# A change to a kernel

A Trainium2 kernel in raw Bass. Each change is traced through the code before it is run; then its result is given, and at the end why.

## The inputs

From the reference program:

~~~python
kernel_name = 'mk_recurrent_d1_jaxref_r8_ce7b84'
~~~

The reference program's inputs, by name, type and shape:

~~~text
L0_attn_x: float32 [8, 512, 128]
L0_attn_A: float32 [64, 64]
L0_attn_dt_A: float32 []
L0_attn_B_w: float32 [64, 128]
L0_attn_B_b: float32 [64]
L0_attn_C_w: float32 [64, 128]
L0_attn_C_b: float32 [64]
L0_attn_D_w: float32 [128, 64]
L0_attn_D_b: float32 [128]
L0_attn_conv_w: float32 [128, 1, 3]
L0_attn_conv_b: float32 [128]
L0_attn_gate_w: float32 [256, 128]
L0_attn_gate_b: float32 [256]
L0_attn_ln_in_g: float32 [128]
L0_attn_ln_in_b: float32 [128]
L0_attn_ln_st_g: float32 [64]
L0_attn_ln_st_b: float32 [64]
L0_ffn_ln_gamma: float32 [128]
L0_ffn_ln_beta: float32 [128]
L0_ffn_abel_w: float32 [128, 128]
L0_ffn_abel_b: float32 [128]
L0_ffn_moe_gate_w: float32 [128, 8]
L0_ffn_moe_gate_b: float32 [8]
L0_ffn_ew1: float32 [8, 128, 256]
L0_ffn_eb1: float32 [8, 256]
L0_ffn_ew2: float32 [8, 256, 128]
L0_ffn_eb2: float32 [8, 128]
L0_ffn_gens: float32 [3, 128, 128]
L0_ffn_gc_w: float32 [256, 1]
L0_ffn_gc_b: float32 [1]
~~~

## The kernel

This version passes the check below. Parts that the changes do not touch are left out, as marked.

~~~python
from contextlib import ExitStack
import concourse.bass as bass
from concourse import mybir
ALU = mybir.AluOpType
ACT = mybir.ActivationFunctionType
AX_X = mybir.AxisListType.X
F32 = mybir.dt.float32
BF16 = mybir.dt.bfloat16
I32 = mybir.dt.int32
P = 128
EPS = 1e-5
SCALE_STEPS = 5
# ... lines 13 to 16 left out
SEG = 16
# ... lines 18 to 20 left out
FIRST_STEP = 12
# ... lines 22 to 32 left out
def build(nc, I, out):
    NB, T, H = I["L0_attn_x"].shape
    S = I["L0_attn_A"].shape[0]
    E, _, F = I["L0_ffn_ew1"].shape
# ... lines 37 to 39 left out
    NS = NB * SUB
    L = T // SEG
# ... lines 42 to 53 left out
    with ExitStack() as ctx:
        sems = {}
        def sem(name):
            if name not in sems:
                sems[name] = ctx.enter_context(nc.semaphore(name))
            return sems[name]
        def sb(name, shape, dt=F32):
            return ctx.enter_context(nc.sbuf_tensor(name, shape, dt))
        banks = [ctx.enter_context(nc.psum_tensor(f"bank{i}", [P, 512], F32)) for i in range(8)]
        ident = sb("ident", [P, P])
        ones = sb("ones", [P, P])
# ... lines 65 to 67 left out
        earlier = sb("earlier", [P, P])
        restart = sb("restart", [P, E, 2, NS])
# ... lines 70 to 73 left out
        rank = sb("rank", [P, NS, E])
# ... lines 75 to 78 left out
        col = {n: cols[:, i:i + 1] for i, n in enumerate(names)}
        conv_w = cols[:, 10:13]
        conv_w1 = cols[:, 13:14]
# ... lines 82 to 96 left out
        xT = sb("xT", [P, NB, T])
        gi = sb("gi", [P, NB, T])
# ... lines 99 to 105 left out
        bias_all3 = sb("bias3", [P, 2, SUB, P], BF16)
        bias3 = bias_all3[0:3]
        D_b3, gate_b3 = (bias3[:, i].rearrange("a s h -> a (s h)") for i in range(2))
        ones_all3 = sb("ones3", [P, P], BF16)
# ... lines 110 to 112 left out
        mgb_all = bcast[:, 2 * P:2 * P + E]
        bias_src = sb("bias_src", [S, 2, P])
        bias_all = sb("bias_all", [P, 3, S])
# ... lines 116 to 118 left out
        B_wT = sb("B_wT", [P, S])
# ... lines 120 to 133 left out
        Mx = sb("Mx", [S, S])
        pick = sb("pick", [S, 2, P])
        Mrep = sb("Mrep", [P, 2, S])
        AbC = sb("AbC", [S, S])
# ... lines 138 to 140 left out
        X = sb("X", [P, NS, P])
# ... lines 142 to 144 left out
        xaT = sb("xaT", [P, NB, T])
        Dv = sb("Dv", [P, L, S])
# ... lines 147 to 178 left out
        N_W = 21
# ... lines 180 to 182 left out
        lg, oh1, oh2, rest = (records[:, i * NS * E:(i + 1) * NS * E].rearrange("p (q e) -> p q e", e=E) for i in range(4))
        hits, places = (records[:, i * NS * E:(i + 2) * NS * E].rearrange("p (e j q) -> p e j q", e=E, j=2) for i in (4, 6))
# ... lines 185 to 198 left out
        row_shift_i = sb("row_shift_i", [P, TILES], I32)
        token_rows_i = sb("token_rows_i", [P, TILES], I32)
# ... lines 201 to 210 stand in the diff
            def load(dst, src, name="weights_loaded"):
                sp.dma_start(dst, src).then_inc(sem(name), 16)
# ... lines 213 to 254 left out
            sp.wait_ge(sem("sort_tables"), 1)
            sp.wait_ge(sem("eb2_stored"), 16)
            sp.dma_start(experts[0:3, :, F + K * W + K:], eb2_parts.rearrange("e a w -> a e w")).then_inc(sem("eb2_stored"), 16)
        def front_gpsimd(pool):
# ... lines 259 to 296 left out
            pool.tensor_copy(row_number, iota_i[:, 0:NS].unsqueeze(2)).then_inc(sem("sort_tables"), 1)
# ... lines 298 to 317 left out
            t.then_inc(sem("bias3_ready"), 1)
            pool.wait_ge(sem("affine"), NB)
            pool.tensor_copy(xpad[:, L + 1, 0:P - 1], xpad[:, 1, 1:P]).then_inc(sem("edges"), 1)
            pool.wait_ge(sem("edges"), 1)
            pool.memset(xpad[:, L + 1, SEG - 1:P:SEG], 0.0).then_inc(sem("edges"), 1)
            pool.tensor_copy(xpad[:, 0, 1:P], xpad[:, L, 0:P - 1]).then_inc(sem("edges"), 1)
# ... lines 324 to 327 left out
            for j in range(2):
                pool.tensor_copy(eb2_part[:, j, 0:W], x).then_inc(sem("eb2_parts"), 1)
                pool.wait_ge(sem("eb2_parts"), 2 * j + 1)
                pool.tensor_tensor(eb2_rest[:, j], x, eb2_part[:, j, 0:W], ALU.subtract).then_inc(sem("eb2_parts"), 1)
                pool.wait_ge(sem("eb2_parts"), 2 * j + 2)
# ... lines 333 to 342 stand in the diff
            def ew2_transposes(q):
                if q == 0:
# ... lines 345 to 348 left out
            def gate_in(i):
                pe.wait_ge(sem("conv"), i + 1)
                if i < 2:
                    pe.wait_ge(sem("ew2T_copied"), i + 1)
# ... lines 353 to 372 stand in the diff
                for k in range(K):
                    t = pe.matmul(banks[1 + e % 2][:, k * W:(k + 1) * W], ew2T[:, e, k, :], Rall[:, :], start=True, stop=True)
                t.then_inc(sem("ew2_rotated"), 1)
            def router(n):
# ... lines 377 to 383 stand in the diff
                t.then_inc(sem("router"), 1)
            pe.wait_ge(sem("expm_loaded"), 48)
# ... lines 386 to 390 left out
            pe.matmul(banks[2][0:S, 0:1], ones[0:1, 0:S], dt_row, start=True, stop=True).then_inc(sem("expm_in"), 1)
            for k in range(TAYLOR - 1, 0, -1):
# ... lines 393 to 405 left out
                if k == 3:
                    pe.wait_ge(sem("weights_loaded"), 16 * N_W)
                    pe.transpose(banks[7][:, 464:464 + E], eb2[:, :], ident[0:E, 0:E])
                    pe.transpose(banks[7][:, 480:480 + E * K], eb1_rows[:, :], ident[0:E * K, 0:E * K])
# ... lines 410 to 422 stand in the diff
                pe.wait_ge(sem("squared_T"), k + 1)
# ... lines 424 to 426 left out
                for m in range(4):
# ... lines 428 to 488 stand in the diff
                part = slice(i * NS // 4, (i + 1) * NS // 4)
# ... lines 490 to 493 left out
            def affine(n):
                act.wait_ge(sem("zT"), n + 1)
# ... lines 496 to 502 stand in the diff
                act.activation(conv_tile(n), xpad[:, n * SUB + 1:(n + 1) * SUB + 1, :], ACT.Identity, bias=col["conv_b"], scale=conv_w1)\
                   .then_inc(sem("conv_centre"), 1)
            def gate(i):
                act.wait_ge(sem("gate_in"), i + 1)
                act.activation(gi[:, conv_order[i], :], banks[3 + i % 2][:, :], ACT.Tanh, scale=0.5, bias=half_gate_b).then_inc(sem("gate_read"), 1)
            def rotated_copy(e):
                act.wait_ge(sem("ew2_rotated"), e + 1)
                act.copy(experts[:, e, F:F + K * W], banks[1 + e % 2][:, 0:K * W]).then_inc(sem("ew2r_ready"), 1)
            act.wait_ge(sem("small_T"), 1)
            act.copy(gate_wT[:, :, :], banks[0][:, 0:2 * P].rearrange("p (j h) -> p j h", j=2))
            act.copy(B_wT[:, :], banks[0][:, 2 * P:2 * P + S]).then_inc(sem("small_copied"), 1)
# ... lines 514 to 517 left out
            act.copy(D_wT[S:P, 1, :], banks[0][S:P, 384:512]).then_inc(sem("small_copied"), 1)
# ... lines 519 to 522 left out
            act.activation(tmp, var, ACT.Sqrt, bias=eps_col[:, :]).then_inc(sem("std_ready"), 1)
            act.wait_ge(sem("var_ready"), 2)
            act.activation(tmp, tmp2, ACT.Sqrt, bias=eps_col[:, :]).then_inc(sem("std_ready"), 1)
# ... lines 526 to 530 left out
            act.copy(eb2T[:, :], banks[7][:, 464:464 + E]).then_inc(sem("rows_copied"), 1)
# ... lines 532 to 537 stand in the diff
                else:
# ... lines 539 to 578 stand in the diff
            steps = {"norm_step": 0, "matrix_step": 0, "routing_step": 0}
            def step(ins, name):
                steps[name] += 1
                ins.then_inc(sem(name), 1)
                dve.wait_ge(sem(name), steps[name])
# ... lines 584 to 589 left out
            def z_tile(n):
                for s in range(SUB):
                    q = n * SUB + s
                    t = dve.tensor_scalar(z_rows[:, q, :], X[:, q, :], rz[:, q:q + 1], nmz[:, q:q + 1], ALU.mult, ALU.add)
                t.then_inc(sem("z_ready"), 1)
            def conv(*tiles):
                for i in tiles:
                    n = conv_order[i]
                    dve.wait_ge(sem("conv_centre"), i + 1)
                    if n == NB - 1:
                        dve.wait_ge(sem("edges"), 2)
                    elif n == 0:
                        dve.wait_ge(sem("edges"), 4)
                    else:
                        dve.wait_ge(sem("affine"), n + 2)
                    o = conv_tile(n)
                    dve.scalar_tensor_tensor(out=o, in0=xpad[:, n * SUB:(n + 1) * SUB, :], scalar=conv_w[:, 0:1], in1=o, op0=ALU.mult, op1=ALU.add)\
                       .then_inc(sem("conv_before"), 1)
                for i in tiles:
                    n = conv_order[i]
                    o = conv_tile(n)
# ... lines 611 to 625 stand in the diff
                    dve.tensor_tensor(mean, st[:, :, 1], st[:, :, 4], ALU.add)
                    dve.tensor_tensor(tmp, st[:, :, 1], st[:, :, 4], ALU.subtract)
                    step(dve.tensor_tensor(var, st[:, :, 2], st[:, :, 5], ALU.add), "norm_step")
# ... lines 629 to 653 left out
            half = 0.5 ** SCALE_STEPS
# ... lines 655 to 658 left out
            dve.tensor_scalar(XT[0:S, 3, 0:S], banks[1][0:S, 384:384 + S], dt_col, half, ALU.mult, ALU.mult).then_inc(sem("expm_arg"), 1)
            dve.wait_ge(sem("expm_arg"), 1)
            dve.scalar_tensor_tensor(out=EX, in0=XE, scalar=1.0 / TAYLOR, in1=ident4, op0=ALU.mult, op1=ALU.add).then_inc(sem("taylor"), 1)
            for k in range(TAYLOR - 1, 0, -1):
# ... lines 663 to 665 left out
                elif k >= 3:
                    norm_statistics(5 - k)
                elif k == 2:
# ... lines 669 to 742 stand in the diff
            step(dve.tensor_reduce(rows_e, totals, AX_X, ALU.add), "routing_step")
            step(dve.tensor_scalar(tiles_e, rows_e, 1.0 / ROWS, 0.498, ALU.mult, ALU.add), "routing_step")
            step(dve.tensor_scalar(tiles_e, tiles_e, 8388608.0, None, ALU.add), "routing_step")
            step(dve.tensor_scalar(tiles_e, tiles_e, -8388608.0, None, ALU.add), "routing_step")
            step(dve.tensor_tensor_scan(ends_e.rearrange("p h e -> p (h e)"), restart_e[:, :, :].rearrange("p h e -> p (h e)"),
                                        tiles_e.rearrange("p h e -> p (h e)"), 0.0, ALU.mult, ALU.add), "routing_step")
            step(dve.tensor_tensor(first_e, ends_e, tiles_e, ALU.subtract), "routing_step")
            step(dve.tensor_scalar(first_e, first_e, float(ROWS), -1.0, ALU.mult, ALU.add), "routing_step")
            step(dve.tensor_tensor(last_e[:, 0], first_e, totals[:, :, :, 0], ALU.add), "routing_step")
            dve.tensor_tensor(last_e[:, 1], first_e, rows_e, ALU.add)
            dve.tensor_tensor(shift_e[:, :, 0, :].rearrange("p e h -> p h e"), first_e, sums[:, :, :, 0], ALU.add)
            step(dve.tensor_tensor(shift_e[:, :, 1, :].rearrange("p e h -> p h e"), last_e[:, 0], sums[:, :, :, 1], ALU.add), "routing_step")
            all_places = places[:, :, :, :].rearrange("p e j (h q) -> p (e j h) q", h=HALVES)
            step(dve.tensor_tensor(all_places, all_places, shift_e[:, :, :, :].rearrange("p e j h -> p (e j h)").unsqueeze(2).broadcast_to([P, 2 * HALVES * E, Q]), ALU.add), "routing_step")
            for j, (one, chosen) in enumerate(((oh1, hits1), (oh2, hits2))):
                dve.tensor_tensor(one, places[:, :, j, :].rearrange("p e q -> p q e"), chosen, ALU.mult).then_inc(sem("own_place"), 1)
            for j, one in enumerate((oh1, oh2)):
                dve.wait_ge(sem("own_place"), j + 1)
# ... lines 761 to 770 stand in the diff
                                   tile_at[:, :, :].unsqueeze(3).broadcast_to([P, HALVES, HALF_TILES, E - 1]), ALU.is_le), "routing_step")
            step(dve.tensor_reduce(expert_f[:, :, :], past, AX_X, ALU.add), "routing_step")
            dve.tensor_copy(expert_of[:, :], expert_f[:, :, :].rearrange("p h t -> p (h t)")).then_inc(sem("tiles_known"), 1)
            for i in range(2):
                step(dve.tensor_tensor(beyond, last_e[:, i].unsqueeze(2).broadcast_to([P, HALVES, HALF_TILES, E]),
                                       slot_at[:, :, :].unsqueeze(3).broadcast_to([P, HALVES, HALF_TILES, E]), ALU.is_lt), "routing_step")
                step(dve.tensor_reduce(row_shift[:, i], beyond, AX_X, ALU.add), "routing_step")
# ... lines 778 to 795 stand in the diff
            cubic(dve, y_now, z_now, y_now, "root", 1, MAGIC_LINEAR, MAGIC_CONST)
# ... lines 797 to 810 left out
        start_now, new_old, kept_old, secant_x, secant_y = (starts[:, i] for i in range(5))
# ... lines 812 to 959 left out
        def vector_round(dve, r):
            def step(turn, count, prev, u, d):
                dve.wait_ge(sem("state"), turn)
                dve.transpose(wT[:, :], prev).then_inc(sem("state_T"), 1)
                exact_root(count, prev, rs[:, u:u + 1])
                dve.wait_ge(sem("product"), turn)
                dve.scalar_tensor_tensor(out=ring[:, u, :], in0=psY, scalar=rs[:, u:u + 1], in1=d, op0=ALU.mult, op1=ALU.add)\
                   .then_inc(sem("state"), 1)
# ... lines 968 to 993 left out
            dve.tensor_tensor(ring[:, 0, :], psY, Dv[:, 0, :], ALU.add).then_inc(sem("state"), 1)
            for k in range(1, UNROLL):
                if k == HALF:
                    dve.wait_ge(sem("stored"), r * (2 * L // HALF) + 4)
                step(at + k + 1, r * L + k, ring[:, k - 1, :], k, Dv[:, k, :])
            with dve.Fori(1, L // UNROLL) as j:
                for u in range(UNROLL):
                    if u % HALF == 0:
                        dve.wait_ge(sem("stored"), r * (2 * L // HALF) + j * 4 + 2 * (u // HALF) + 2)
                    dve.wait_ge(sem("state"), at + j * UNROLL + u + 1)
                    dve.tensor_copy(ends[:, :], Dv[:, ds(j * UNROLL + u, 1), :].squeeze(1)).then_inc(sem("d_copied"), 1)
                    dve.wait_ge(sem("d_copied"), r * (L - UNROLL) + (j - 1) * UNROLL + u + 1)
# ... lines 1006 to 1009 left out
            dve.tensor_scalar(ends[:, :], last, Rho[:, L:L + 1], None, ALU.mult).then_inc(sem("state_T"), 1)
            dve.wait_ge(sem("product"), at + PER)
            dve.wait_ge(sem("stored"), (r + 1) * (2 * L // HALF) + 2)
# ... lines 1013 to 1043 left out
        STEPS = (L - FIRST_STEP) + (ROUNDS - 1) * L
        def round_of(t):
            r, k = divmod(t + FIRST_STEP, L)
# ... lines 1047 to 1069 stand in the diff
            return banks[1 + g % 2][:, 0:F]
        def out_bank(g):
# ... lines 1072 to 1084 left out
        def factor_part(dve, n, part):
# ... lines 1086 to 1090 left out
            elif part == 1:
                dve.wait_ge(sem("factor"), factors_before(n) + 1)
                dve.tensor_reduce(u, products, AX_X, ALU.add).then_inc(sem("factor"), 1)
# ... lines 1094 to 1105 left out
        def value_part(dve, n, i):
            _, _, _, a, rest_g = factors(n)
# ... lines 1108 to 1127 left out
        def summed_part(dve, n, s):
            _, _, _, _, twice_g = factors(n)
# ... lines 1130 to 1172 left out
        def scalar_mix(act, n, t):
            _, u, th, _, _ = factors(n)
# ... lines 1175 to 1232 left out
        def state_affine(act, again, n):
            act.wait_ge(sem("cs_T"), NB * again + n + 1)
            act.activation(csT[:, 2 * n:2 * n + 2, :], bank_in[:, 0:2 * P].rearrange("p (k n) -> p k n", k=2), ACT.Identity,
                           scale=col["ln_st_g"], bias=col["ln_st_b"]).then_inc(sem("state_affine"), 1)
# ... lines 1237 to 1288 left out
        def summed_at(t):
            for n in range(SUMMED, NB):
                if 0 <= t - MIX_AT[n] < SUB:
                    return n, t - MIX_AT[n]
            return None
        def tail_at(t, first):
            n, off = divmod(t - LAST - first, SUB)
            return n if off == 0 and 0 <= n < NB else None
        with nc.Block() as block:
            @block.tensor
            def _(pe):
# ... lines 1300 to 1310 left out
                def abel_transposes(n):
                    pe.wait_ge(sem("abel"), n + 1)
                    pe.wait_ge(sem("gate"), n + 1)
# ... lines 1314 to 1317 left out
                def C_proj(n):
# ... lines 1319 to 1321 left out
                    pe.matmul(bank_side[:, :], C_wT[:, :, :].rearrange("p a n -> p (a n)"), xaT[:, n, :], start=True, stop=True).then_inc(sem("C_proj"), 1)
# ... lines 1323 to 1329 left out
                def layer1(g):
                    w, _, _, _ = record_of(g)
# ... lines 1332 to 1336 left out
                def layer2(g):
                    _, w, _, bias = record_of(g)
# ... lines 1339 to 1344 left out
                    pe.matmul(o, ones_all3[:, :], bias, start=False, stop=True).then_inc(sem("rows_done"), 1)
# ... lines 1346 to 1359 left out
                def keep_warm(times, bank):
                    for _ in range(times):
                        pe.matmul(banks[bank][:, :], ones_all3[:, :], bias_all3[:, 1].rearrange("p s h -> p (s h)"), start=True, stop=True)
                front_tensor(pe)
                pe.wait_ge(sem("eb2_copied"), 1)
                pe.wait_ge(sem("ew2r_ready"), E)
# ... lines 1366 to 1386 stand in the diff
                            rows_transpose(j)
                        if j >= 3:
                            layer2(j - 3)
                    if t in ABEL_AT:
# ... lines 1391 to 1414 left out
            def _(act):
                def C_rows(n):
                    act.wait_ge(sem("C_proj"), n + 1)
                    for a in range(2):
                        half = slice(a * S, (a + 1) * S)
# ... lines 1420 to 1422 left out
                def abel_gelu(n):
# ... lines 1424 to 1426 left out
                    act.activation(abel_now, bank_pre[:, :].rearrange("p (s h) -> p s h", s=SUB), ACT.Gelu, bias=abel_b_col).then_inc(sem("abel"), 1)
                def gate_tanh(n):
                    act.wait_ge(sem("gate_pre"), n + 1)
                    act.activation(gi[:, n, :], bank_side[:, :], ACT.Tanh, scale=0.5).then_inc(sem("gate"), 1)
                def abel_copies(n):
# ... lines 1432 to 1437 left out
                    act.activation(dot_h[:, q + 3:q + 4], bank_side[:, P:W], ACT.Identity, scale=0.5, bias=half_gc_b).then_inc(sem("abel_rows"), 1)
                def rows_transposed(g):
# ... lines 1440 to 1442 left out
                    act.activation(rows_T[:, g % 2, :], bank_in[:, 0:P], ACT.Identity, scale=col["ln_gamma"], bias=col["ln_beta"]).then_inc(sem("rows_T"), 1)
                def gelus(g):
                    _, _, bias, _ = record_of(g)
# ... lines 1446 to 1458 left out
                act.activation(neg_half[:, :], ident[:, :], ACT.Identity, scale=-0.5).then_inc(sem("neg_half"), 1)
                for t in range(STEPS + 12):
# ... lines 1461 to 1481 left out
                    n = tail_at(t, 6)
                    if n is not None:
                        state_affine(act, 0, n)
                fallback(act, None, scalar_redo)
# ... lines 1486 to 1491 stand in the diff
                    if n is not None:
                        scaled_by_C(dve, 0, n)
                    n = tail_at(t, 11)
                    if n is not None:
# ... lines 1496 to 1522 left out
            def _(pool):
# ... lines 1524 to 1564 left out
            def _(sp):
# ... lines 1566 to 1592 left out
                sp.wait_ge(sem("ew2r_ready"), E)
# ... lines 1594 to 1619 left out
def kernel(**inputs):
# ... lines 1621 to 1625 left out
    arrays, I = {}, {}
    for name in _INS:
# ... lines 1628 to 1631 left out
        I[name] = nc.dram_tensor(f"in_{name}", a.shape, _mybir.dt.from_np(a.dtype), kind="ExternalInput").ap()
# ... lines 1633 to 1636 left out
~~~

## The check

Each version is built for the chip and then run in the instruction-level simulator with its race detector on. The run must end, and the outputs must be finite and agree with the reference within bounds. A version can fail by a data race, a semaphore race, a deadlock, NaN or inf, wrong values, a read of memory that it has not written, or a refusal by the build. The simulator fills memory that was never written with NaN and refuses most reads of bytes that still belong to an earlier tile. The race detector takes semaphore waits and drains, with what follows from them, as order. Queue order serves between TensorE's matmuls and transposes, except in the row-tile case below; on another engine it does not order a compute instruction's write after an earlier compute instruction's read, whatever the distance. It also counts as data races, when nothing orders them, two engines on one PSUM bank and 32-partition quadrant, reads included; two matmuls from different row tiles of one tiling mode into one bank and quadrant; and two Pool instructions in which different Q7 cores both read or both write the same 16 partitions, the cores being counted from each operand's start partition. A wait on an engine's compute instruction covers its earlier compute instructions. Most reads of SBUF or PSUM bytes last written under another tensor's name are refused, padding included.

## Change 1, to the kernel above

~~~diff
--- before.py
+++ after.py
@@ -201,10 +201,28 @@
         top = sb("top", [P, 6, NS])
         m1, m2, r_1, r_2, tw, margin = (top[:, i, :] for i in range(6))
         w1, w2 = weights[:, :, 0], weights[:, :, 1]
-        conv_order = list(range(1, NB)) + [0]
-        group_order = [1, 2, 3, 0]
+        conv_order = list(range(1, NB - 1)) + [0, NB - 1]
+        group_order = [1, 2, 0, 3]
         def per_expert(ap):
             return ap.unsqueeze(2).broadcast_to([P, NS, E])
+        def B_bank(i):
+            return (banks[5], banks[3], banks[5], banks[4])[i]
+        def B_half(pe, i, half):
+            g = group_order[i]
+            for k in range(4 * half, 4 * half + 4):
+                x = gi[:, 2 * g + k // 4, (k % 4) * P:(k % 4 + 1) * P]
+                t = pe.matmul(B_bank(i)[:, k * S:(k + 1) * S], x, B_wT[:, :], start=True, stop=True)
+            if half:
+                t.then_inc(sem("B_proj"), 1)
+        def gated(dve, i):
+            n = conv_order[i]
+            dve.wait_ge(sem("gate_read"), i + 1)
+            dve.scalar_tensor_tensor(out=gi[:, n, :], in0=gi[:, n, :], scalar=1.0, in1=xaT[:, n, :], op0=ALU.add, op1=ALU.mult).then_inc(sem("gated"), 1)
+        def B_copy(dve, i):
+            g = group_order[i]
+            dve.wait_ge(sem("B_proj"), i + 1)
+            dve.tensor_tensor(Dv[:, g * 8:g * 8 + 8, :], B_bank(i)[:, :].rearrange("p (k n) -> p k n", n=S),
+                              bias_all[:, 2, :].unsqueeze(1).broadcast_to([P, 8, S]), ALU.add).then_inc(sem("B_copied"), 1)
         def conv_tile(n):
             return xaT[:, n, :].rearrange("p (k n) -> p k n", k=SUB)
         def front_sync(sp):
@@ -333,10 +351,16 @@
                 x = eb2_rest[:, j]
             pool.tensor_copy(eb2_part[:, 2, 0:W], x).then_inc(sem("eb2_parts"), 1)
         def front_tensor(pe):
+            def own_rows(n):
+                if n % 2:
+                    pe.wait_ge(sem("odd_rows"), n // 2 + 1)
+                else:
+                    pe.wait_ge(sem("even_rows"), n // 2 + 1)
             def z_transposes(n):
                 pe.wait_ge(sem("z_ready"), n + 1)
                 if n >= 2:
-                    pe.wait_ge(sem("zT_used"), n - 1)
+                    pe.wait_ge(sem("affine"), n - 1)
+                    own_rows(n - 2)
                 for s in range(SUB):
                     t = pe.transpose(banks[7 * (n % 2)][:, s * P:(s + 1) * P], z_rows[:, n * SUB + s, :], ident[:, :])
                 t.then_inc(sem("zT"), 1)
@@ -353,20 +377,19 @@
                 else:
                     pe.wait_ge(sem("gate_read"), i - 1)
                 pe.matmul(banks[3 + i % 2][:, :], gate_wT[:, 1, :], xaT[:, conv_order[i], :], start=True, stop=True).then_inc(sem("gate_in"), 1)
-            def tokens_product(bank, src, w, i, name):
-                g = group_order[i]
-                for k in range(8):
-                    x = src[:, 2 * g + k // 4, (k % 4) * P:(k % 4 + 1) * P]
-                    t = pe.matmul(banks[bank][:, k * S:(k + 1) * S], x, w, start=True, stop=True)
-                t.then_inc(sem(name), 1)
             def B_product(i):
-                pe.wait_ge(sem("gated"), min(2 * i + 3, NB))
-                if i >= 2:
-                    pe.wait_ge(sem("B_copied"), i - 1)
-                elif i == 0:
+                if i == 0:
+                    pe.wait_ge(sem("gated"), 3)
                     pe.wait_ge(sem("ew2T_copied"), 3)
                     pe.wait_ge(sem("B_centred"), 1)
-                tokens_product(5 * (1 - i % 2), gi, B_wT[:, :], i, "B_proj")
+                else:
+                    pe.wait_ge(sem("gated"), 5)
+                    pe.wait_ge(sem("gate_read"), NB - 1)
+                B_half(pe, i, 0)
+                B_half(pe, i, 1)
+            def keep_clock(times):
+                for _ in range(times):
+                    pe.matmul(banks[2][:, :], ones_all3[:, :], bias_all3[:, 1].rearrange("p s h -> p (s h)"), start=True, stop=True)
             def ew2_rotation(e):
                 if e >= 2:
                     pe.wait_ge(sem("ew2r_ready"), e - 1)
@@ -377,7 +400,7 @@
                 if n == 0:
                     pe.wait_ge(sem("small_loaded"), 32)
                     pe.wait_ge(sem("ew2T_copied"), 4)
-                pe.wait_ge(sem("zT_used"), n + 1)
+                own_rows(n)
                 for q in range(n * SUB, (n + 1) * SUB):
                     x = xT[:, n, (q % SUB) * P:(q % SUB + 1) * P]
                     t = pe.matmul(banks[6][:, q * E:(q + 1) * E], x, router_w[:, :], start=True, stop=True)
@@ -410,13 +433,15 @@
                     pe.matmul(banks[7][:, 0:2 * P], ones[0:1, :], gc_w_row, start=True, stop=True)
                     pe.matmul(banks[7][:, 2 * P:2 * P + E], ones[0:1, :], mgb_row, start=True, stop=True)
                     pe.matmul(banks[7][:, 2 * P + E:2 * P + E + 1], ones[0:1, :], gc_b_row, start=True, stop=True).then_inc(sem("rows_all"), 1)
+                if k == 1:
+                    pe.wait_ge(sem("small_copied"), 2)
+                    z_transposes(0)
             pe.wait_ge(sem("taylor"), TAYLOR)
             for m in range(4):
                 t = pe.transpose(banks[2][:, m * P:(m + 1) * P], EX[:, m, :], ident[:, :])
             t.then_inc(sem("exp_T"), 1)
-            pe.wait_ge(sem("small_copied"), 2)
-            z_transposes(0)
             pe.wait_ge(sem("rows_copied"), 1)
+            z_transposes(1)
             for k in range(SCALE_STEPS):
                 if k:
                     pe.wait_ge(sem("squared"), k)
@@ -428,61 +453,51 @@
                     t = pe.matmul(banks[2][:, m * P:(m + 1) * P], EX[:, m, :], ET[:, m, :], start=True, stop=True)
                 t.then_inc(sem("square_T"), 1)
                 if k < 3:
-                    z_transposes(2 * k + 1)
                     z_transposes(2 * k + 2)
+                    z_transposes(2 * k + 3)
+                if k == 0:
+                    router(0)
+                elif k < 3:
+                    router(2 * k - 1)
+                    router(2 * k)
                 elif k == 3:
-                    z_transposes(7)
-                else:
-                    gate_in(0)
-                if k == 1:
-                    router(0)
-                elif k >= 2:
-                    router(2 * k - 3)
-                    router(2 * k - 2)
+                    router(5)
+                    router(6)
+                    router(7)
             pe.wait_ge(sem("squared"), SCALE_STEPS)
             pe.wait_ge(sem("squared_T"), SCALE_STEPS + 1)
             pe.matmul(banks[1][:, 0:P], ET[:, 1, :], EX[:, 2, :], start=True, stop=True).then_inc(sem("rot"), 1)
-            gate_in(1)
-            router(NB - 1)
             pe.wait_ge(sem("rot_copied"), 1)
             pe.matmul(banks[1][:, P:2 * P], ET[:, 0, :], R23[:, :], start=True, stop=True).then_inc(sem("rot"), 1)
-            gate_in(2)
             pe.wait_ge(sem("scan_matrix"), 2)
-            pe.wait_ge(sem("zT_used"), NB)
+            pe.wait_ge(sem("affine"), NB)
             for i, m in enumerate((center, AbC)):
                 pe.matmul(banks[7][:, i * S:(i + 1) * S], bias_src[:, i, :], m[:, :], start=True, stop=True)
             for c in range(2):
                 t = pe.matmul(banks[7][:, 2 * S + c * S:2 * S + (c + 1) * S], pick[:, c, :], Mx[:, :], start=True, stop=True)
             t.then_inc(sem("scan_bias"), 1)
-            gate_in(3)
-            pe.wait_ge(sem("rot_copied"), 2)
             pe.wait_ge(sem("rot_copied"), 3)
             ew2_rotation(0)
             ew2_rotation(1)
-            gate_in(4)
-            ew2_rotation(2)
-            ew2_rotation(3)
-            gate_in(5)
-            ew2_rotation(4)
-            ew2_rotation(5)
-            gate_in(6)
-            ew2_rotation(6)
-            ew2_rotation(7)
             pe.wait_ge(sem("scan_biases"), 1)
             pe.matmul(banks[7][0:E, 256:256 + W], eb2T[:, :], Rall[:, :], start=True, stop=True).then_inc(sem("eb2_rotated"), 1)
-            gate_in(7)
-            B_product(0)
+            for e in range(2, E):
+                ew2_rotation(e)
+            pe.wait_ge(sem("ew2r_ready"), E)
+            pe.wait_ge(sem("bias3_ready"), 1)
+            keep_clock(6)
             pe.wait_ge(sem("counted"), 1)
             pe.wait_ge(sem("logits_read"), 1)
             pe.matmul(banks[6][:, 256:256 + 2 * HALVES * E], earlier[:, :], places[:, :, :, Q - 1:NS:Q], start=True, stop=True)
             pe.matmul(banks[6][:, 288:288 + 2 * HALVES * E], ones[:, :], places[:, :, :, Q - 1:NS:Q], start=True, stop=True).then_inc(sem("count_sums"), 1)
+            for i in range(NB):
+                gate_in(i)
+                keep_clock(2)
+            B_product(0)
             B_product(1)
-            B_product(2)
-            pe.wait_ge(sem("B_copied"), 1)
-            for k in range(8, 16):
-                t = pe.matmul(banks[1][:, 0:S], ones[:, :], Dv[:, k, :], start=(k == 8), stop=(k == 15))
-            t.then_inc(sem("drive_sum"), 1)
-            B_product(3)
+            keep_clock(4)
+            pe.wait_ge(sem("mean_drive"), 1)
+            pe.matmul(banks[1][:, 0:S], ones[:, :], new_old, start=True, stop=True).then_inc(sem("drive_sum"), 1)
         def front_scalar(act):
             xr = I["L0_attn_x"].rearrange("b (q k) h -> (b q) k h", k=L)
             for i in range(4):
@@ -496,7 +511,8 @@
                 z = banks[7 * (n % 2)][:, :]
                 act.activation(xpad[:, n * SUB + 1:(n + 1) * SUB + 1, :], z.rearrange("p (k n) -> p k n", k=SUB), ACT.Identity,
                                bias=col["ln_in_b"], scale=col["ln_in_g"]).then_inc(sem("affine"), 1)
-                act.activation(xT[:, n, :], z, ACT.Identity, bias=col["ln_beta"], scale=col["ln_gamma"]).then_inc(sem("zT_used"), 1)
+                if n % 2 == 0:
+                    act.activation(xT[:, n, :], z, ACT.Identity, bias=col["ln_beta"], scale=col["ln_gamma"]).then_inc(sem("even_rows"), 1)
             def conv_centre(i):
                 n = conv_order[i]
                 act.wait_ge(sem("affine"), n + 1)
@@ -532,6 +548,8 @@
             act.wait_ge(sem("rows_copied_a"), 1)
             act.mul(half_gc_b, bcast[:, 2 * P + E:2 * P + E + 1], 0.5)
             act.mul(half_gate_b, col["gate_b_in"], 0.5).then_inc(sem("half_biases"), 1)
+            act.wait_ge(sem("weights_loaded"), 16 * N_W)
+            affine(0)
             for k in range(SCALE_STEPS + 1):
                 if k == 0:
                     act.wait_ge(sem("exp_T"), 1)
@@ -539,40 +557,27 @@
                     act.wait_ge(sem("square_T"), k)
                 act.copy(ET[:, :, :], banks[2][:, :].rearrange("p (m n) -> p m n", m=4)).then_inc(sem("squared_T"), 1)
                 if k == 0:
-                    affine(0)
-                    act.wait_ge(sem("half_columns"), 1)
+                    affine(1)
                 elif k <= 3:
-                    affine(2 * k - 1)
                     affine(2 * k)
+                    affine(2 * k + 1)
                 elif k == 4:
-                    affine(7)
+                    act.wait_ge(sem("z_ready"), NB)
                     for i in range(3):
                         conv_centre(i)
-            for i in range(3, 6):
+            for i in range(3, NB):
                 conv_centre(i)
             act.wait_ge(sem("half_biases"), 1)
             act.activation(junk_col[:, :], eps_col[:, :], ACT.Gelu)
-            act.wait_ge(sem("bias3_ready"), 1)
-            gate(0)
-            conv_centre(6)
-            conv_centre(7)
-            gate(1)
-            gate(2)
-            gate(3)
             rotated_copy(0)
             rotated_copy(1)
-            gate(4)
-            rotated_copy(2)
-            rotated_copy(3)
-            gate(5)
-            rotated_copy(4)
-            rotated_copy(5)
-            gate(6)
-            rotated_copy(6)
-            rotated_copy(7)
             act.wait_ge(sem("eb2_rotated"), 1)
             act.copy(eb2r[:, :], banks[7][0:E, 256:256 + W]).then_inc(sem("eb2_copied"), 1)
-            gate(7)
+            for e in range(2, E):
+                rotated_copy(e)
+            act.wait_ge(sem("bias3_ready"), 1)
+            for i in range(NB):
+                gate(i)
             act.wait_ge(sem("margin"), 1)
             act.activation(tw, margin, ACT.Tanh, scale=0.5).then_inc(sem("margin_tanh"), 1)
         def front_vector(dve):
@@ -611,15 +616,9 @@
                     dve.wait_ge(sem("conv_before"), i + 1)
                     dve.scalar_tensor_tensor(out=o, in0=xpad[:, n * SUB + 2:(n + 1) * SUB + 2, :], scalar=conv_w[:, 2:3], in1=o, op0=ALU.mult, op1=ALU.add)\
                        .then_inc(sem("conv"), 1)
-            def gated(i):
-                n = conv_order[i]
-                dve.wait_ge(sem("gate_read"), i + 1)
-                dve.scalar_tensor_tensor(out=gi[:, n, :], in0=gi[:, n, :], scalar=1.0, in1=xaT[:, n, :], op0=ALU.add, op1=ALU.mult).then_inc(sem("gated"), 1)
-            def B_copy(i):
-                g = group_order[i]
-                dve.wait_ge(sem("B_proj"), i + 1)
-                dve.tensor_tensor(Dv[:, g * 8:g * 8 + 8, :], banks[5 * (1 - i % 2)][:, :].rearrange("p (k n) -> p k n", n=S),
-                                  bias_all[:, 2, :].unsqueeze(1).broadcast_to([P, 8, S]), ALU.add).then_inc(sem("B_copied"), 1)
+            def odd_rows(n):
+                dve.wait_ge(sem("zT"), n + 1)
+                dve.tensor_scalar(xT[:, n, :], banks[7][:, :], col["ln_gamma"], col["ln_beta"], ALU.mult, ALU.add).then_inc(sem("odd_rows"), 1)
             def norm_statistics(part):
                 if part == 0:
                     dve.wait_ge(sem("stats"), NB)
@@ -669,74 +668,68 @@
                     z_tile(0)
                 else:
                     z_tile(1)
+                    z_tile(2)
                 dve.wait_ge(sem("taylor_product"), TAYLOR - k)
                 dve.scalar_tensor_tensor(out=EX, in0=banks[1][:, :].rearrange("p (m n) -> p m n", m=4), scalar=1.0 / k, in1=ident4,
                                          op0=ALU.mult, op1=ALU.add).then_inc(sem("taylor"), 1)
             dve.wait_ge(sem("weights_loaded"), 16 * N_W)
-            dve.tensor_scalar(conv_w1, conv_w[:, 1:2], 1.0, None, ALU.add).then_inc(sem("half_columns"), 1)
+            dve.tensor_scalar(conv_w1, conv_w[:, 1:2], 1.0, None, ALU.add)
             dve.tensor_scalar(bias_src[:, 0, :], ones[0:S, :], col["B_b"][0:S], None, ALU.mult)
             dve.tensor_scalar(bias_src[:, 1, :], ones[0:S, :], col["ln_st_b"][0:S], None, ALU.mult)
+            def chosen_rank(logits, m, r, onehot, chosen):
+                step(dve.tensor_tensor(onehot, logits, per_expert(m), ALU.is_equal), "routing_step")
+                step(dve.tensor_tensor(onehot, onehot, rank[:, :, :], ALU.mult), "routing_step")
+                step(dve.tensor_reduce(r, onehot, AX_X, ALU.max), "routing_step")
+                step(dve.tensor_tensor(chosen, rank[:, :, :], per_expert(r), ALU.is_equal), "routing_step")
+            def largest(logits, m, r, onehot, chosen):
+                step(dve.tensor_reduce(m, logits, AX_X, ALU.max), "routing_step")
+                chosen_rank(logits, m, r, onehot, chosen)
+            hits1, hits2 = (hits[:, :, j, :].rearrange("p e q -> p q e") for j in range(2))
             for k in range(SCALE_STEPS):
-                if k < 3:
+                if k == 0:
+                    z_tile(3)
+                    odd_rows(1)
+                elif k < 3:
                     z_tile(2 * k + 2)
-                    if k < 2:
-                        z_tile(2 * k + 3)
+                    z_tile(2 * k + 3)
+                    odd_rows(2 * k + 1)
                 elif k == 3:
-                    z_tile(7)
+                    odd_rows(7)
                 else:
-                    conv(0)
+                    dve.wait_ge(sem("router"), NB)
+                    dve.wait_ge(sem("sort_tables"), 1)
+                    dve.tensor_tensor(lg, banks[6][:, 0:NS * E].rearrange("p (s e) -> p s e", s=NS),
+                                      mgb_all.unsqueeze(1).broadcast_to([P, NS, E]), ALU.add).then_inc(sem("logits_read"), 1)
+                    dve.wait_ge(sem("logits_read"), 1)
+                    largest(lg, m1, r_1, oh1, hits1)
                 dve.wait_ge(sem("square_T"), k + 1)
                 dve.tensor_copy(EX, banks[1][:, :].rearrange("p (m n) -> p m n", m=4)).then_inc(sem("squared"), 1)
             dve.wait_ge(sem("squared"), SCALE_STEPS)
             step(dve.tensor_reduce(row_mean[0:S], EX[0:S, 3, 0:S], AX_X, ALU.add), "matrix_step")
             step(dve.tensor_scalar(row_mean[0:S], row_mean[0:S], 1.0 / S, None, ALU.mult), "matrix_step")
             dve.tensor_scalar(AbC[:, :], EX[0:S, 3, 0:S], row_mean[0:S], None, ALU.subtract).then_inc(sem("scan_matrix"), 1)
+            dve.wait_ge(sem("scan_matrix"), 1)
+            dve.tensor_scalar(Mx[:, :], AbC[:, :], col["ln_st_g"][0:S], None, ALU.mult).then_inc(sem("scan_matrix"), 1)
             dve.wait_ge(sem("rot"), 1)
             dve.tensor_copy(R23[:, :], banks[1][:, 0:P]).then_inc(sem("rot_copied"), 1)
-            dve.wait_ge(sem("scan_matrix"), 1)
-            dve.tensor_scalar(Mx[:, :], AbC[:, :], col["ln_st_g"][0:S], None, ALU.mult).then_inc(sem("scan_matrix"), 1)
-            conv(1, 2)
+            step(dve.scalar_tensor_tensor(out=rest, in0=hits1, scalar=-3e38, in1=lg, op0=ALU.mult, op1=ALU.add), "routing_step")
+            step(dve.tensor_reduce(m2, rest, AX_X, ALU.max), "routing_step")
             dve.wait_ge(sem("rot"), 2)
             dve.tensor_copy(Rall[:, 0:P], banks[1][:, P:2 * P]).then_inc(sem("rot_copied"), 1)
             dve.wait_ge(sem("rot_copied"), 2)
             dve.tensor_tensor_reduce(R23[:, :], Rall[:, 0:P], gc_w_all[:, P:2 * P], 1.0, 0.0, ALU.mult, ALU.add, rot_gc).then_inc(sem("rot_copied"), 1)
+            chosen_rank(rest, m2, r_2, oh2, hits2)
+            dve.tensor_tensor(margin, m1, m2, ALU.subtract).then_inc(sem("margin"), 1)
+            dve.wait_ge(sem("scan_bias"), 1)
+            dve.tensor_copy(Mrep[:, :, :], banks[7][:, 2 * S:4 * S].rearrange("p (c n) -> p c n", c=2))
+            dve.tensor_copy(bias_all[:, 0:2, :], banks[7][:, 0:2 * S].rearrange("p (c n) -> p c n", c=2)).then_inc(sem("scan_biases"), 1)
+            dve.tensor_tensor_scan(places[:, :, :, :].rearrange("p e j q -> p (e j q)"), restart[:, :, :, :].rearrange("p e j q -> p (e j q)"),
+                                   hits[:, :, :, :].rearrange("p e j q -> p (e j q)"), 0.0, ALU.mult, ALU.add).then_inc(sem("counted"), 1)
             dve.wait_ge(sem("small_copied"), 1)
             step(dve.tensor_reduce(row_mean_b, B_wT[:, :], AX_X, ALU.add), "matrix_step")
             step(dve.tensor_scalar(row_mean_b, row_mean_b, 1.0 / S, None, ALU.mult), "matrix_step")
             dve.tensor_scalar(B_wT[:, :], B_wT[:, :], row_mean_b, 0.5, ALU.subtract, ALU.mult).then_inc(sem("B_centred"), 1)
-            gated(0)
-            conv(3, 4)
-            dve.wait_ge(sem("scan_bias"), 1)
-            dve.tensor_copy(Mrep[:, :, :], banks[7][:, 2 * S:4 * S].rearrange("p (c n) -> p c n", c=2))
-            dve.tensor_copy(bias_all[:, 0:2, :], banks[7][:, 0:2 * S].rearrange("p (c n) -> p c n", c=2)).then_inc(sem("scan_biases"), 1)
-            gated(1)
-            conv(5)
-            dve.wait_ge(sem("scan_biases"), 1)
-            dve.tensor_tensor(bias_all[:, 2, :], bias_all[:, 0, :], bias_all[:, 1, :], ALU.add).then_inc(sem("scan_biases"), 1)
-            gated(2)
-            conv(6, 7)
-            def largest(logits, m, r, onehot, chosen):
-                step(dve.tensor_reduce(m, logits, AX_X, ALU.max), "routing_step")
-                step(dve.tensor_tensor(onehot, logits, per_expert(m), ALU.is_equal), "routing_step")
-                step(dve.tensor_tensor(onehot, onehot, rank[:, :, :], ALU.mult), "routing_step")
-                step(dve.tensor_reduce(r, onehot, AX_X, ALU.max), "routing_step")
-                step(dve.tensor_tensor(chosen, rank[:, :, :], per_expert(r), ALU.is_equal), "routing_step")
-            hits1, hits2 = (hits[:, :, j, :].rearrange("p e q -> p q e") for j in range(2))
-            dve.wait_ge(sem("router"), NB)
-            dve.wait_ge(sem("sort_tables"), 1)
-            dve.tensor_tensor(lg, banks[6][:, 0:NS * E].rearrange("p (s e) -> p s e", s=NS),
-                              mgb_all.unsqueeze(1).broadcast_to([P, NS, E]), ALU.add).then_inc(sem("logits_read"), 1)
-            dve.wait_ge(sem("logits_read"), 1)
-            largest(lg, m1, r_1, oh1, hits1)
-            gated(3)
-            step(dve.scalar_tensor_tensor(out=rest, in0=hits1, scalar=-3e38, in1=lg, op0=ALU.mult, op1=ALU.add), "routing_step")
-            largest(rest, m2, r_2, oh2, hits2)
-            dve.tensor_tensor(margin, m1, m2, ALU.subtract).then_inc(sem("margin"), 1)
-            dve.wait_ge(sem("sort_tables"), 1)
-            dve.tensor_tensor_scan(places[:, :, :, :].rearrange("p e j q -> p (e j q)"), restart[:, :, :, :].rearrange("p e j q -> p (e j q)"),
-                                   hits[:, :, :, :].rearrange("p e j q -> p (e j q)"), 0.0, ALU.mult, ALU.add).then_inc(sem("counted"), 1)
-            gated(4)
-            gated(5)
+            conv(0)
             dve.wait_ge(sem("count_sums"), 1)
             sums = banks[6][:, 256:256 + 2 * HALVES * E].rearrange("p (e j h) -> p h e j", h=HALVES, j=2)
             totals = banks[6][:, 288:288 + 2 * HALVES * E].rearrange("p (e j h) -> p h e j", h=HALVES, j=2)
@@ -761,10 +754,18 @@
                 dve.tensor_reduce(slots_f[:, j], one, AX_X, ALU.add).then_inc(sem("own_slot"), 1)
             dve.wait_ge(sem("own_slot"), 2)
             dve.tensor_copy(slots[:, :, :], slots_f[:, :, :]).then_inc(sem("slots_ready"), 1)
-            for i in range(6, NB):
-                gated(i)
-            B_copy(0)
-            B_copy(1)
+            gated(dve, 0)
+            conv(1, 2)
+            dve.wait_ge(sem("scan_biases"), 1)
+            dve.tensor_tensor(bias_all[:, 2, :], bias_all[:, 0, :], bias_all[:, 1, :], ALU.add).then_inc(sem("scan_biases"), 1)
+            gated(dve, 1)
+            conv(3)
+            gated(dve, 2)
+            conv(4)
+            gated(dve, 3)
+            conv(5)
+            gated(dve, 4)
+            conv(6, 7)
             dve.wait_ge(sem("scan_biases"), 2)
             dve.tensor_scalar(bias_all[:, 1, :], bias_all[:, 1, :], first_col[:, :], None, ALU.mult).then_inc(sem("scan_biases"), 1)
             step(dve.tensor_tensor(past, ends_e[:, :, 0:E - 1].unsqueeze(2).broadcast_to([P, HALVES, HALF_TILES, E - 1]),
@@ -778,18 +779,35 @@
                 step(dve.tensor_tensor(row_shift[:, i], row_shift[:, i], expert_f[:, :, :], ALU.subtract), "routing_step")
             step(dve.tensor_tensor(row_shift[:, 1], row_shift[:, 1], slot_at[:, :, :], ALU.mult), "routing_step")
             dve.tensor_tensor(row_shift_i[:, :].rearrange("p (h t) -> p h t", h=HALVES), row_shift[:, 0], row_shift[:, 1], ALU.add).then_inc(sem("tiles_known"), 1)
-            B_copy(2)
-            B_copy(3)
+            B_copy(dve, 0)
+            dve.wait_ge(sem("B_copied"), 1)
+            dve.tensor_reduce(new_old, Dv[:, 8:16, :].rearrange("p k n -> p n k"), AX_X, ALU.add).then_inc(sem("mean_drive"), 1)
+            gated(dve, 5)
+            gated(dve, 6)
             dve.wait_ge(sem("margin_tanh"), 1)
             dve.tensor_scalar(w1, tw, 0.25, 0.25, ALU.mult, ALU.add)
             dve.tensor_scalar(w2, tw, -0.25, 0.25, ALU.mult, ALU.add).then_inc(sem("weights_ready"), 1)
-            dve.wait_ge(sem("B_copied"), 4)
-            dve.wait_ge(sem("scan_biases"), 3)
-            dve.tensor_tensor(Dv[:, 0, :], Dv[:, 0, :], bias_all[:, 1, :], ALU.subtract)
+            B_copy(dve, 1)
+        def late_front(dve, t):
+            if t == 0:
+                gated(dve, 7)
+            elif t == 4:
+                dve.wait_ge(sem("B_copied"), 2)
+                B_copy(dve, 2)
+            elif t == 5:
+                dve.wait_ge(sem("B_copied"), 3)
+                dve.wait_ge(sem("scan_biases"), 3)
+                dve.tensor_tensor(Dv[:, 0, :], Dv[:, 0, :], bias_all[:, 1, :], ALU.subtract).then_inc(sem("scan_biases"), 1)
+            elif t == 10:
+                B_copy(dve, 3)
+            elif t == 12:
+                dve.wait_ge(sem("B_copied"), 4)
+            elif t == L - FIRST_STEP:
+                dve.wait_ge(sem("scan_biases"), 4)
         def first_start(dve):
             dve.wait_ge(sem("drive_sum"), 1)
             dve.tensor_scalar(kept_old, banks[1][:, 0:S], 1.0 / (8 * P), None, ALU.mult).then_inc(sem("mean_drive"), 1)
-            dve.wait_ge(sem("mean_drive"), 1)
+            dve.wait_ge(sem("mean_drive"), 2)
             square(dve, q_now, kept_old).then_inc(sem("norm"), 1)
             dve.wait_ge(sem("norm"), 1)
             first_guess(dve, 1)
@@ -1047,23 +1065,23 @@
             return r, k, t + 1 + r
         LAST = STEPS - L
         SLOTS = TILES + 3
-        FIRST_SLOT = 20
+        FIRST_SLOT = 11
         SLOT_AT = {}
         for t in range(FIRST_SLOT, STEPS):
             if (t - FIRST_SLOT) % 6 != 5 and len(SLOT_AT) < SLOTS:
                 SLOT_AT[t] = len(SLOT_AT)
         assert len(SLOT_AT) == SLOTS
         LAST_SLOT = max(SLOT_AT)
-        ABEL_AT = {0: 0, 4: 1, 8: 2, 12: 3, 16: 4, 25: 5, 43: 6, 61: 7}
-        GATE_AT = {1: 0, 5: 1, 9: 2, 13: 3, 17: 4, 31: 5, 49: 6, 67: 7}
-        ROWS_AT = {3: 0, 7: 1, 11: 2, 15: 3, 19: 4, 37: 5, 55: 6, 73: 7}
-        C_AT = {79: 0, 85: 1, 91: 2, 97: 3, 103: 4, 109: 5, 115: 6, 121: 7}
-        SCATTER_LEAD = 12
-        SCATTERS_AT = {t: (2, 1, 2, 1, 2)[t % 5] for t in range(20)}
-        SCATTERS_AT.update({t: 1 for t in range(20, 25)})
-        SCATTERS_AT.update({t: 1 for t in range(25, 55) if t % 2 == 0})
+        ABEL_AT = {0: 0, 6: 1, 10: 2, 22: 3, 40: 4, 58: 5, 76: 6, 94: 7}
+        GATE_AT = {3: 0, 7: 1, 12: 2, 28: 3, 46: 4, 64: 5, 82: 6, 100: 7}
+        ROWS_AT = {5: 0, 9: 1, 16: 2, 34: 3, 52: 4, 70: 5, 88: 6, 106: 7}
+        C_AT = {108: 0, 109: 1, 110: 2, 111: 3, 112: 4, 113: 5, 114: 6, 116: 7}
+        B_AT = {1: (2, 0), 2: (2, 1), 4: (3, 0), 8: (3, 1)}
+        SCATTER_LEAD = 24
+        SCATTERS_AT = {t: (1, 2, 1, 1, 2)[t % 5] for t in range(15)}
+        SCATTERS_AT.update({t: 1 for t in range(15, 47) if t % 5 in (1, 3, 4)})
         assert SCATTER_LEAD + sum(SCATTERS_AT.values()) == 4 * Q
-        MIX_AT = [79, 86, 93, 100, 122, 127, 132, 137]
+        MIX_AT = [70, 77, 84, 91, 117, 122, 127, 133]
         VALUES_PER_STEP = 2
         SUMMED = NB // HALVES
         def hidden_bank(g):
@@ -1366,21 +1384,26 @@
                 pe.wait_ge(sem("bias3_ready"), 1)
                 pe.wait_ge(sem("sort_tables"), 1)
                 pe.wait_ge(sem("weights_loaded"), 16 * N_W)
-                keep_warm(12, 2)
                 for t in range(STEPS):
                     r, k, turn = round_of(t)
                     if r == ROUNDS - 2 and k == 0:
                         pe.wait_ge(sem("state_T"), turn)
                         pe.matmul(psK, shift[:, :], start_now, start=True, stop=True)
                     tensor_step(pe, turn)
-                    if t < FIRST_SLOT and t not in ABEL_AT and t not in GATE_AT and t not in ROWS_AT:
-                        keep_warm(2, 2)
-                    elif t > LAST_SLOT and t not in C_AT and tail_at(t, 6) is None and tail_at(t, 9) is None and summed_at(t) is None:
+                    if t > LAST_SLOT and t not in C_AT and tail_at(t, 6) is None and tail_at(t, 9) is None and summed_at(t) is None:
                         if t >= MIX_AT[NB - 1]:
                             pe.wait_ge(sem("ffn"), SUMMED + 1)
                         keep_warm(4, 4 if MIX_AT[SUMMED] <= t < MIX_AT[NB - 1] else 1)
+                    if t in B_AT:
+                        i, half = B_AT[t]
+                        pe.wait_ge(sem("gated"), NB - 1 if i == 2 else NB)
+                        pe.wait_ge(sem("B_copied"), 1)
+                        pe.wait_ge(sem("gate_read"), NB)
+                        B_half(pe, i, half)
                     if t in SLOT_AT:
                         j = SLOT_AT[t]
+                        if j == 0:
+                            pe.wait_ge(sem("B_copied"), 4)
                         if 2 <= j < TILES + 2:
                             layer1(j - 2)
                         if j < TILES:
@@ -1486,6 +1509,7 @@
             @block.vector
             def _(dve):
                 def while_waiting(t):
+                    late_front(dve, t)
                     for n in range(NB):
                         vector_mix(dve, n, t)
                     n = tail_at(t, 8)
~~~

### Trace

1. Inventory, in diff order.
- Helpers: `conv_order` becomes 1..6, 0, 7 and `group_order` 1, 2, 0, 3; `B_bank` gives banks 5, 3, 5, 4; `B_half`, `gated` and `B_copy` are lifted out.
- `front_tensor`: `zT_used` is replaced by `affine` plus `own_rows` (`odd_rows`/`even_rows`); z transposes use banks 0 and 7 and move earlier; routers are redistributed; gate and B products move after `count_sums`; `keep_clock` writes bank 2; `drive_sum` becomes one matmul on `new_old`.
- `front_scalar`: `xT` is written only for even n; affines move; the `half_columns` wait goes; rotated copies precede gates.
- `front_vector`: `odd_rows(n)` reads `banks[7]` and writes `xT`; routing moves into the squaring loop; `late_front` takes the last B copies and `Dv[:, 0]`.
- Main loop: FIRST_SLOT, the schedules, `B_AT`, scatter counts, and a `B_copied` 4 wait at slot 0.

2. Orders. Group 1 holds tiles 2 and 3, which are i = 1 and 2: `gated` 3 suffices. Group 2 holds 4 and 5, i = 3 and 4: 5 suffices. Group 0 holds 0 and 1, i = 6 and 0: NB-1 = 7 suffices. Group 3 holds 6 and 7, i = 5 and 7: 8 is needed, and `NB - 1 if i == 2 else NB` asks for it.

3. Banks of the B products. Bank 3 was last used by gate i = 6; `pe.wait_ge(sem("gate_read"), NB - 1)` is 7 reads, which includes it. Bank 4 was last used by gate 7; the `B_AT` branch waits for `gate_read` NB. Bank 5 for i = 2 waits for `B_copied` 1. The banks behind `bank_pre`, `bank_side` and `bank_in` are in lines left out, so a clash there at t = 0..10 cannot be judged.

4. Scatter count. With NB = 8, SUB = 4 and two halves, Q = 16 and 4Q = 64, and the old table agrees: 12 + 32 + 5 + 15 = 64. New: 24, plus 15 steps of pattern (1,2,1,1,2) = 21, plus t in 15..46 with t%5 in 1, 3, 4 = 18 through t = 44 and one more at 46 = 19. The sum is 64, so the assert holds.

5. Do waits close a cycle in the front? PE: `squared_T`, square, `z_transposes`, routers, then `rot`. DVE needs `router` NB at k = 4. PE issues routers 5 to 7 at k = 3, the last of them after `own_rows(7)`, which is `odd_rows` 4. DVE gives that at k = 3 before waiting `square_T` 4, needing only `zT` 8, issued at k = 2. ACT gives affine 6 and 7 at k = 3. At k = 2, PE's `z_transposes(6)` needs `affine` 5 and `even_rows` 3; ACT's `affine(4)` at k = 2 runs after `square_T` 2, already posted. `z_transposes(7)` needs `affine` 6 and `odd_rows` 3; both need only `zT` 6, posted at k = 1. No cycle appears.

6. Later front. ACT runs rotated copies 0 and 1, then waits `eb2_rotated`. PE issues rotations 0 and 1, waits `scan_biases` 1, and posts `eb2_rotated`. DVE posts `scan_biases` 1 after `scan_bias`, which PE posted before the rotations. `count_sums` needs `counted`, which needs nothing later from PE. The gates then run on `conv`, and `conv(0)` precedes DVE's `count_sums` wait. Not cyclic.

7. Removed `half_columns`. ACT reads `conv_w1` in `conv_centre`, first at k = 4, after `act.wait_ge(sem("z_ready"), NB)`. `z_ready` 8 comes from `z_tile(7)` at k = 2, later on DVE than the `conv_w1` write, and a wait on an engine's compute instruction covers its earlier compute instructions. That read is ordered.

8. `keep_clock` bank 2. Rotations used banks 1 and 2, and `pe.wait_ge(sem("ew2r_ready"), E)` stands before the first fill. Both operands were used by `keep_warm` behind waits on `bias3_ready`, `sort_tables` and `weights_loaded`. `bias3_ready` is waited here; `weights_loaded` was waited at k == 3 of the Taylor loop; `sort_tables` follows through DVE's wait before `squared` 5. Nothing is missing.

9. Bank 7, overwrite side. `odd_rows(n)` reads all of bank 7. The next transposes into it call `own_rows(n - 2)`, and the scan-bias matmuls come after `router(7)`, whose `own_rows(7)` waits `odd_rows` 4. With the waits on `affine` n - 1 and `affine` NB that stand there too, PE writes are ordered after both readers.

10. Bank 7, reader against reader. ACT: `affine(n)` waits `act.wait_ge(sem("zT"), n + 1)` and then runs the `xpad` activation on `z = banks[7 * (n % 2)]`. DVE: `dve.wait_ge(sem("zT"), n + 1)` then `dve.tensor_scalar(xT[:, n, :], banks[7][:, :], ...)`. Does anything order the two for n = 1?
- ACT reaches `affine(1)` at k = 0 after its `ET` copy and `squared_T` 1. DVE reaches `odd_rows(1)` at k = 0 after `z_tile(3)`.
- From ACT to DVE: between the last Taylor update and `odd_rows(1)`, DVE waits only for `weights_loaded` and `zT` 2. The wait on `square_T` 1 stands after `odd_rows(1)`, and `square_T` 1 follows `squared_T` 1, which precedes `affine(1)` anyway. No wait on `affine` precedes the DVE read.
- From DVE to ACT: `affine(1)` waits for `exp_T` through the loop and for `zT` 2; it waits for no `odd_rows`. `exp_T` depends on `taylor`, before `odd_rows(1)`.
So the two reads are unordered.

11. Do n = 3, 5 and 7 repeat it? At k = 1, ACT's `affine(3)` waits `square_T` 1 and `zT` 4; DVE's `odd_rows(3)` comes after `squared` 1, also `zT` 4. Neither waits for the other. For n = 7 at k = 3 the same holds. Both engines cover 128 partitions, so all four quadrants of bank 7 are shared.

12. Is a pair of reads harmless? The Trainium skill's PSUM page says no: ScalarE read with VectorE read on one bank and quadrant raises `PSUM_COLLISION`, and colliding readers mostly get wrong data. The check counts it as a data race too. Before the change both activations of a tile sat on ACT, so only one engine read the bank; moving the odd `xT` to DVE introduces the pair.

13. Remaining places. `new_old` is reduced after `B_copied` 1, PE waits `mean_drive` 1, and `first_start` waits 2. `late_front` has `B_copied` 2 at t = 4 (row 16), 4 at t = 12 (row 24), and `scan_biases` 4 at t = 20 (row 0), matching the rows of `Dv` then in use. The `odd_rows` scalars are two fp32 columns, which VectorE accepts.

14. Weighing. Counts, deadlock order and operand legality hold as printed; the hidden bank names in step 3 stay open. The fault met first is in the front: ACT's `affine(1)` and DVE's `odd_rows(1)` both read bank 7 with only `zT` 2 as their common predecessor. It holds on every schedule, since no semaphore path joins them. The forecast is a data race on a PSUM bank.

Verdict before the run: it fails with a data race (chance of passing: 8 in 100).

### Result

The version failed with a data race.

~~~text
PsumBankConflict: PSUM bank conflict (core 0): Activation READ(bank7) and the earlier DVE READ(bank7) both use PSUM bank 7, partitions 0-31, and nothing orders them: the earlier instruction is DVE instruction #86 and engine Activation is only synchronized with DVE instructions through #78.
Prior Instruction I-4681 : DVE TensorScalarPtr wait:S[zT]>=2 out=[dt.float32@xT_set+512:[[4096, 128], [1, 512]]] in=[dt.float32@bank7_set:[[512, 128], [1, 512]], dt.float32@cols_set+4:[[26, 128], [1, 1]], dt.float32@cols_set+5:[[26, 128], [1, 1]]] op0=AluOpType.mult reverse0=False op1=AluOpType.add reverse1=False apply_transpose=False is_tensor_scalar_addr=False is_scalar_tensor_tensor=False is_tensor_tensor_scan=False negate_second_output=False  update:S[odd_rows]++1
Current Instruction I-3414 : ACT Activation wait:S[zT]>=2 out=[dt.float32@xpad_set+640:[[4352, 128], [1, 512]]] in=[dt.float32@bank7_set:[[512, 128], [1, 512]], dt.float32@cols_set+1:[[26, 128], [1, 1]], dt.float32@cols_set:[[26, 128], [1, 1]], 0] func=ActivationFunctionType.Identity  update:S[affine]++1
~~~

## Trying a fix

Step 10 already found this. The earlier read, DVE #86, is `odd_rows(1)`, writing `xT_set+512`; the current one is ACT's `affine(1)`, writing `xpad_set+640`. Both wait only `zT` 2. The repair must order the two readers of each odd tile.

~~~diff
--- before.py
+++ after.py
@@ -618,5 +618,5 @@
                        .then_inc(sem("conv"), 1)
             def odd_rows(n):
-                dve.wait_ge(sem("zT"), n + 1)
+                dve.wait_ge(sem("affine"), n + 1)
                 dve.tensor_scalar(xT[:, n, :], banks[7][:, :], col["ln_gamma"], col["ln_beta"], ALU.mult, ALU.add).then_inc(sem("odd_rows"), 1)
             def norm_statistics(part):
~~~

`affine` n + 1 follows ACT's read and, through it, `zT` n + 1, so tiles 1, 3, 5 and 7 are all covered. ACT posts `affine` 2, 4, 6 and 8 without needing the same tile's `odd_rows`; its `square_T` waits concern products already issued, so no cycle appears. PE still waits for both readers before overwriting bank 7. The main risk is a second fault hidden behind this one, above all the hidden bank names around `B_AT` and the new schedules. Chance of passing: 66 in 100.

The patched version passed the check.

The pass confirms that waiting for `affine` orders the readers of bank 7 and closes no cycle; the patched version was not run on a chip. It cures the fault with one line for tiles 1, 3, 5 and 7, and `odd_rows` stays on DVE. What it gives up is the overlap of that read with ACT's `xpad` activation of the same tile. No other printed place needs the same mend.

## Why change 1 failed

The rule that decides the case comes from the check and from the Trainium skill's PSUM page: two engines on one bank and 32-partition quadrant must be ordered, reads included. Before the change both reads of a tile stood in `affine(n)` on ACT, so no second engine read the bank there.

A chip would be at risk too (not run): the skill page reports that overlapping ScalarE and VectorE reads of one bank and quadrant raise `PSUM_COLLISION` and mostly return wrong data.

The trace in hindsight. Steps 10 and 12 decided it and hold: the first found the unordered pair, the second gave the rule that makes two reads a fault. Step 14 overstates one point: `zT` 2 is not the only common predecessor, since both engines also wait for `weights_loaded` and both reads follow the last Taylor update; none of these orders the two reads. Recounted and holding: the scatter sum 24 + 21 + 19 = 64, the `gated` counts 3, 5, 7 and 8, and rows 16, 24 and 0 at t = 4, 12 and 20. Tiles 3, 5 and 7 in step 11 were not reached by the failing run. Step 3 left the main-loop bank names open; the pass of the patched version settles that for the simulator only.

To carry over. When an access to a PSUM bank moves to another engine, check that waits or drains, or what follows from them, order it against every other engine's access to the same bank and 32-partition quadrant, reads included; a shared wait on the producer does not order two readers.
